# A change to a kernel

A Trainium2 kernel in Tile. Each change is traced through the code before it is run; then its result is given, and at the end why.

## The inputs

From the reference program:

~~~python
kernel_name = 'mk_xattn_ffn_d2_seqx_r4_85f874'
~~~

The reference program's inputs, by name, type and shape:

~~~text
x: float32 [8, 100, 512]
ctx_512: float32 [8, 361, 128]
L0_xattn_Wq: float32 [512, 512]
L0_xattn_Wkv_expand: float32 [1024, 128]
L0_xattn_Wout: float32 [512, 512]
L0_ffn_Wg: float32 [8, 512]
L0_ffn_W1: float32 [8, 352, 512]
L0_ffn_W2: float32 [8, 352, 512]
L0_ffn_W3: float32 [8, 512, 352]
L1_xattn_Wq: float32 [2048, 512]
L1_xattn_w_kc_q: float32 [16, 128, 384]
L1_xattn_w_kc_kv: float32 [16, 128, 128]
L1_xattn_W_qr: float32 [16, 384, 64]
L1_xattn_W_kr: float32 [16, 128, 64]
L1_xattn_Wo: float32 [512, 2048]
L1_ffn_w_gate_up: float32 [2816, 512]
L1_ffn_w_down: float32 [512, 1408]
~~~

## The kernel

This version passes the check below. Parts that the changes do not touch are left out, as marked.

~~~python
import math
from contextlib import ExitStack
import numpy as np
import concourse.bass as bass
import concourse.tile as tile
from concourse import mybir
from concourse.bass import ds, ts
from concourse.masks import make_identity
from concourse._compat import with_exitstack
F32 = mybir.dt.float32
BF16 = mybir.dt.bfloat16
I32 = mybir.dt.int32
AF = mybir.ActivationFunctionType
ALU = mybir.AluOpType
AX = mybir.AxisListType
P = 128
B, S, D = 8, 100, 512
N = B * S
L, DC = 361, 128
KC = D // P
NT = (N + P - 1) // P
ROWS = [min(P, N - t * P) for t in range(NT)]
HALF = N // 2
NH0, HD0 = 16, 32
NE, HE = 8, 352
CAP = 256
W = D + 4
NR = NT * P
HCH = [(0, 128), (128, 128), (256, 96)]
NH1, R1, CQ = 16, 64, 384
LC, LP = 3, 121
NI = 1408
OT, IT = 2 * NI // P, NI // P
LN_EPS = 1e-5
QMAX, QEPS = 127.0, 1e-8
RND = 1.5 * 2.0**23
NEG = -1e30
# ... lines 38 to 45 left out
):
    nc = tc.nc
    def open_pool(name, bufs=1, side="left"):
        guard = tc.tile_pool(name=name, bufs=bufs, side=side)
        pool = guard.__enter__()
        return pool, lambda: guard.__exit__(None, None, None)
    psum = ctx.enter_context(tc.tile_pool(name="psum", bufs=8, space=bass.MemoryType.PSUM))
    keep = ctx.enter_context(tc.tile_pool(name="keep", bufs=1))
    small = ctx.enter_context(tc.tile_pool(name="small", bufs=4))
    rows = ctx.enter_context(tc.tile_pool(name="rows", bufs=2))
    def bank(dtype=F32):
        cols = 512 if dtype == F32 else 1024
        return psum.tile([P, cols], dtype, tag="bank", name="bank")
    turn = [0]
    def evacuate(dst, src):
        turn[0] += 1
        if turn[0] % 2:
            nc.vector.tensor_copy(dst, src)
        else:
            nc.scalar.copy(dst, src)
    ident = keep.tile([P, P], F32, tag="ident", name="ident")
    make_identity(nc, ident)
    ident_bf = keep.tile([P, P], BF16, tag="ident_bf", name="ident_bf")
    nc.vector.tensor_copy(ident_bf, ident)
    ln_eps = keep.tile([P, 1], F32, tag="ln_eps", name="ln_eps")
    nc.vector.memset(ln_eps, LN_EPS)
    SB = NE * CAP // P
# ... lines 73 to 75 left out
    xs = [keep.tile([P, D], F32, tag=f"x{t}", name=f"x{t}") for t in range(NT)]
    def layernorm(t, xn=None):
        r = ROWS[t]
        stats = small.tile([P, 6], F32, tag="stats", name="stats")
        nc.vector.bn_stats(stats[:r], xs[t][:r])
        mv = small.tile([P, 2], F32, tag="mv", name="mv")
        nc.vector.bn_aggr(mv[:r], stats[:r])
        sd = small.tile([P, 1], F32, tag="sd", name="sd")
        nc.scalar.activation(sd[:r], mv[:r, 1:2], AF.Sqrt, bias=ln_eps[:r])
        rstd = small.tile([P, 1], F32, tag="rstd", name="rstd")
        nc.vector.reciprocal(rstd[:r], sd[:r])
        if xn is None:
            xn = rows.tile([P, D], F32, tag="xn", name="xn")
        nc.vector.tensor_scalar(
            xn[:r], xs[t][:r], mv[:r, 0:1], rstd[:r], ALU.subtract, ALU.mult
        )
        return xn
    def layernorm_transposed(xnT):
        for t, r in enumerate(ROWS):
            xn = layernorm(t)
            pt = bank().rearrange("p (c q) -> p c q", c=KC)
            for c in range(KC):
                nc.tensor.transpose(pt[:, c, :r], xn[:r, ts(c, P)], ident[:r, :r])
            evacuate(xnT[:, :, ds(t * P, r)], pt[:, :, :r])
    def quantise(v, q, scale, tmp, r, n):
        amax = small.tile([P, 1], F32, tag="amax", name="amax")
        nc.vector.tensor_reduce(amax[:r], v, AX.X, ALU.max, apply_absolute_value=True)
        nc.vector.tensor_scalar(scale, amax[:r], 1.0 / QMAX, QEPS, ALU.mult, ALU.max)
        inv = small.tile([P, 1], F32, tag="inv", name="inv")
        nc.vector.reciprocal(inv[:r], scale)
        nc.vector.tensor_scalar(tmp, v, inv[:r], RND, ALU.mult, ALU.add)
        nc.vector.tensor_scalar(q, tmp, RND, None, ALU.subtract)
    fold, close_fold = open_pool("fold", side="right")
    ate, close_ate = open_pool("attn0_early", side="right")
    at, close_at = open_pool("attn0")
    atw, close_atw = open_pool("attn0w", bufs=2)
    zeros = at.tile([P, D], F32, tag="zeros", name="zeros")
    nc.gpsimd.memset(zeros, 0.0)
    nobody = at.tile([P, SB, W - D], F32, tag="nobody", name="nobody")
    nc.gpsimd.memset(nobody, 0.0)
    nc.gpsimd.iota(
        nobody[:, :, 3].rearrange("p (e i) -> p e i", e=NE), pattern=[[0, NE], [P, CAP // P]],
        base=NR, channel_multiplier=1, allow_small_or_imprecise_dtypes=True,
    )
    ctx0 = ate.tile([P, B, S], F32, tag="ctx0", name="ctx0")
    wkv_sb = ate.tile([P, 2 * D], F32, tag="wkv", name="wkv_sb")
    wq_sb = ate.tile([P, KC, D], F32, tag="wq", name="wq_sb")
    xnT = ate.tile([P, KC, N], F32, tag="xnT", name="xnT0")
    wout_sb = at.tile([P, KC, D], F32, tag="wout", name="wout_sb")
    def load_x(t):
        nc.sync.dma_start(xs[t][: ROWS[t]], x[ds(t * P, ROWS[t]), :])
    load_x(0)
    nc.sync.dma_start(wkv_sb[:, :D], wkv0[:, :D])
    nc.sync.dma_start(ctx0[:, : B // 2], ctx_t[:, : B // 2, 0:S])
    load_x(1)
    nc.sync.dma_start(wq_sb, wq0.rearrange("(c p) o -> p c o", p=P))
    load_x(2)
    load_x(3)
    nc.sync.dma_start(wkv_sb[:, D:], wkv0[:, D:])
    nc.sync.dma_start(ctx0[:, B // 2 :], ctx_t[:, B // 2 :, 0:S])
    for t in range(4, NT):
        load_x(t)
    nc.sync.dma_start(wout_sb, wout0.rearrange("(c p) o -> p c o", p=P))
    slots_in = x_slot[1 : 1 + NE * CAP, :].rearrange("(n p) d -> p n d", p=P)
    nc.sync.dma_start(slots_in[:, :, :D], zeros.unsqueeze(1).to_broadcast([P, SB, D]))
# ... lines 141 to 145 left out
    mask = at.tile([S, 4, S], BF16, tag="mask", name="mask")
# ... lines 147 to 151 left out
    kT = at.tile([P, KC, N], F32, tag="kT", name="kT")
    oT = at.tile([P, KC, N], F32, tag="oT", name="oT")
    mv0 = at.tile([P, NT, 2], F32, tag="mv0", name="mv0")
    nc.gpsimd.memset(mv0, 1.0)
    sd0 = at.tile([P, NT], F32, tag="sd0", name="sd0")
    rstd0 = at.tile([P, NT], F32, tag="rstd0", name="rstd0")
    mvs = keep.tile([P, NT, 2], F32, tag="mvs", name="mvs")
# ... lines 159 to 163 left out
    def keys(h, o0=0, o1=KC):
        for o in range(o0, o1):
            pk = bank()
            nc.tensor.matmul(
                pk[:, :HALF], wkv_sb[:, ts(o, P)],
                ctx0[:, ds(h * 4, 4), :], start=True, stop=True,
            )
            nc.scalar.copy(kT[:, o, ts(h, HALF)], pk[:, :HALF])
    def token_stats(mvs, t0, t1):
        for t in range(t0, t1):
            r = ROWS[t]
            stats = small.tile([P, 6], F32, tag="stats", name="stats")
            nc.vector.bn_stats(stats[:r], xs[t][:r])
            nc.vector.bn_aggr(mvs[:r, t, :], stats[:r])
    def token_scales(mvs, sds, rstds, t0, t1):
        nc.scalar.activation(sds[:, t0:t1], mvs[:, t0:t1, 1], AF.Sqrt, bias=ln_eps)
        nc.vector.reciprocal(rstds[:, t0:t1], sds[:, t0:t1])
    def token_norm(t):
        r = ROWS[t]
        xn = ate.tile([P, D], F32, tag="xn0", name=f"xn0_{t}", bufs=NT)
        nc.vector.tensor_scalar(
            xn[:r], xs[t][:r], mv0[:r, t, 0:1], rstd0[:r, t : t + 1], ALU.subtract, ALU.mult
        )
        return xn
    def token_columns(t, xn):
        r = ROWS[t]
        pt = bank().rearrange("p (c q) -> p c q", c=KC)
        for c in range(KC):
            nc.tensor.transpose(pt[:, c, :r], xn[:r, ts(c, P)], ident[:r, :r])
        nc.scalar.copy(xnT[:, :, ds(t * P, r)], pt[:, :, :r])
    def queries0(b, n, parts=(0, 1)):
        per = 4 // n
        if parts[0] == 0:
            qT = atw.tile([P, KC, n * S], F32, tag=f"qT{n}", name=f"qT{b}")
# ... lines 198 to 213 left out
    def context_values(b):
        pv = bank()
        nc.tensor.matmul(pv[:S], ctx0[:, b, :], wkv_sb[:, D:], start=True, stop=True)
        v = atw.tile([S, D], F32, tag="v", name=f"v{b}", bufs=4)
        nc.scalar.copy(v, pv[:S])
        return v
    def attn0_scores(b, qT):
# ... lines 221 to 233 left out
        s = atw.tile([S, NH0, S], F32, tag="s", name=f"s{b}")
        mx = atw.tile([S, NH0], F32, tag="mx", name="mx")
        sm = atw.tile([S, NH0], F32, tag="sm", name="sm")
        return sc, s, mx, sm
    def less_max(sc, s, mx, j):
        rows4 = sc[j][:S, : 4 * S].rearrange("p (g k) -> p g k", g=4)
        nc.vector.tensor_reduce(mx[:, ts(j, 4)], rows4, AX.X, ALU.max)
        nc.vector.tensor_tensor(
            s[:, ts(j, 4), :], rows4,
            mx[:, ts(j, 4)].unsqueeze(2).to_broadcast([S, 4, S]), ALU.subtract,
        )
    def exponentials(s, half):
        nc.scalar.activation(s[:, ts(half, 8), :], s[:, ts(half, 8), :], AF.Exp)
    def shares(s, sm, half):
        part = s[:, ts(half, 8), :]
        nc.vector.tensor_reduce(sm[:, ts(half, 8)], part, AX.X, ALU.add)
        rs = atw.tile([S, 8], F32, tag="rs", name="rs")
        nc.vector.reciprocal(rs, sm[:, ts(half, 8)])
        nc.gpsimd.tensor_tensor(part, part, rs.unsqueeze(2).to_broadcast([S, 8, S]), ALU.mult)
    def weights_columns(s):
        pT = atw.tile([S, NH0, S], F32, tag="pT", name="pT")
        for j in range(4):
            pt = bank()
            for g in range(4):
                nc.tensor.transpose(pt[:S, ts(g, S)], s[:, 4 * j + g, :], ident[:S, :S])
            nc.scalar.copy(
                pT[:, ts(j, 4), :], pt[:S, : 4 * S].rearrange("p (g k) -> p g k", g=4)
            )
        return pT
    def attn0_values(b, v, pT):
        po = bank()
        for g in range(4):
            for j in range(4):
                nc.tensor.matmul(
                    po[ds(HD0 * j, HD0), ts(g, S)], v[:, ts(4 * g + j, HD0)],
                    pT[:, 4 * j + g, :], start=True, stop=True,
                )
        nc.scalar.copy(
            oT[:, :, ts(b, S)], po[:, : KC * S].rearrange("p (c q) -> p c q", c=KC)
        )
    QD = D // 4
    def project_part(t, po, lhs, rhs, chunks, c0, c1):
        r = ROWS[t]
        for c in range(c0, c1):
            if r == P:
                nc.tensor.matmul(
                    po[:, :D], lhs[:, c, ds(t * P, r)], rhs[:, c, :],
                    start=(c == 0), stop=(c == chunks - 1),
                )
                continue
            for j in range(4):
                nc.tensor.matmul(
                    po[ds(r * j, r), :QD], lhs[:, c, ds(t * P, r)], rhs[:, c, ts(j, QD)],
                    start=(c == 0), stop=(c == chunks - 1),
                )
    def project_add(t, po):
        r = ROWS[t]
        if r == P:
            nc.vector.tensor_tensor(xs[t], po[:, :D], xs[t], ALU.add)
            return
        for j in range(4):
            cols = xs[t][:r, ts(j, QD)]
            nc.vector.tensor_tensor(cols, po[ds(r * j, r), :QD], cols, ALU.add)
    def project_tile(t, lhs, rhs, chunks):
        po = bank()
        project_part(t, po, lhs, rhs, chunks, 0, chunks)
        project_add(t, po)
    queries_of, halves_of, soft, vals, xn0 = {}, {}, {}, {}, {}
    def first_norm(t0, t1):
        token_stats(mv0, t0, t1)
        token_scales(mv0, sd0, rstd0, t0, t1)
        for t in range(t0, t1):
            xn0[t] = token_norm(t)
    def take_values(*batches):
        for b in batches:
            vals[b] = context_values(b)
    def take_columns(*tiles):
        for t in tiles:
            token_columns(t, xn0.pop(t))
    def begin(b):
        soft[b] = attn0_scores(b, queries_of.pop(b))
        for j in range(2):
            less_max(*soft[b][:3], j)
    def first_half(b, between=lambda: None):
        _, s, mx, sm = soft[b]
        exponentials(s, 0)
        less_max(*soft[b][:3], 2)
        between()
        shares(s, sm, 0)
        less_max(*soft[b][:3], 3)
    def second_half(b, between=lambda: None):
        _, s, _, sm = soft[b]
        exponentials(s, 1)
        between()
        shares(s, sm, 1)
    def columns_of_weights(b):
        return weights_columns(soft.pop(b)[1])
    def finish_batch(b, pT):
        attn0_values(b, vals.pop(b), pT)
    for _ in range(2):
        nc.tensor.matmul(bank()[:, :384], zeros[:, :P], zeros[:, :384], start=True, stop=True)
# ... lines 335 to 355 left out
    for b in range(2, 6):
# ... lines 357 to 367 left out
        elif b == 5:
            queries0(6, 2, (1,))
            take_values(6, 7)
        else:
            take_columns(*{2: (4,), 4: (5, 6)}[b])
        if b < 4:
            project_tile(b - 2, oT, wout_sb, KC)
    close_ate()
    ew, close_ew = open_pool("ew", bufs=2, side="right")
    def load_expert(e):
        a = ew.tile([P, KC, HE], F32, tag="w1", name=f"w1_{e}")
        nc.sync.dma_start(a, w1[e].rearrange("(c p) h -> p c h", p=P))
        b = ew.tile([P, KC, HE], F32, tag="w2", name=f"w2_{e}")
        nc.sync.dma_start(b, w2[e].rearrange("(c p) h -> p c h", p=P))
        c = ew.tile([P, 3, D], F32, tag="w3", name=f"w3_{e}")
        for m, (m0, mr) in enumerate(HCH):
            nc.sync.dma_start(c[:mr, m, :], w3[e, ds(m0, mr), :])
        return a, b, c
    fw, close_fw = open_pool("fold_in", bufs=2, side="right")
    wqf = fold.tile([P, KC, NH1 * R1], F32, tag="wqf", name="wqf")
    gp, close_gp = open_pool("gate", side="right")
    GC = P // KC
    wg_sb = gp.tile([P, KC, GC], F32, tag="wg", name="wg_sb")
    nc.gpsimd.memset(wg_sb, 0.0)
    nc.sync.dma_start(wg_sb[:, :, :NE], wg.rearrange("(c p) e -> p c e", p=P))
    add_up = gp.tile([P, NE], F32, tag="add_up", name="add_up")
# ... lines 394 to 397 left out
    def gate_tile(tag, dtype=F32):
        return gp.tile([P, NT, NE], dtype, tag=tag, name=tag)
    def gate_col(tag, dtype=F32):
        return gp.tile([P, NT], dtype, tag=tag, name=tag)
# ... lines 402 to 406 left out
    before = gp.tile([P, P], BF16, tag="before", name="before")
# ... lines 408 to 412 left out
    ones_bf = gp.tile([P, P], BF16, tag="ones_bf", name="ones_bf")
    nc.gpsimd.memset(ones_bf, 1.0)
    spill = gp.tile([P, 2, NT], F32, tag="spill", name="spill")
# ... lines 416 to 419 left out
    x_all = gp.tile([P, NT, W], F32, tag="x_all", name="x_all")
# ... lines 421 to 440 left out
    def gate_norm(t):
        r = ROWS[t]
        nc.sync.dma_start(x_acc[ds(t * P, r), :], xs[t][:r])
        nc.vector.tensor_scalar(
            x_all[:r, t, :D], xs[t][:r], mvs[:r, t, 0:1], rstd_all[:r, t : t + 1],
            ALU.subtract, ALU.mult,
        )
    def gate_columns(t0, t1):
        xT = at.tile([P, KC, (t1 - t0) * P], F32, tag=f"gT{t0}", name=f"gT{t0}")
        for t in range(t0, t1):
            r = ROWS[t]
            pt = bank().rearrange("p (c q) -> p c q", c=KC)
            for c in range(KC):
                nc.tensor.transpose(pt[:, c, :r], x_all[:r, t, ts(c, P)], ident[:r, :r])
            dst = xT[:, :, ds((t - t0) * P, r)]
            if (t - t0) % 2:
                nc.vector.tensor_copy(dst, pt[:, :, :r])
            else:
                nc.scalar.copy(dst, pt[:, :, :r])
        return xT
    def gate_scores(t0, t1, xT):
        n = sum(ROWS[t0:t1])
        parts = at.tile([P, n], F32, tag=f"parts{t0}", name=f"parts{t0}")
# ... lines 464 to 484 left out
    def rank_choices(t0, t1):
# ... lines 486 to 489 left out
        def over_experts(a):
            return a[:, g].unsqueeze(2).to_broadcast([P, n, NE])
        s = score
        for k in range(2):
            m, top, hot = ms[k], tops[k], hots[k]
            nc.vector.tensor_reduce(m[:, g], s[:, g, :], AX.X, ALU.max)
            nc.vector.tensor_tensor(cand[:, g, :], s[:, g, :], over_experts(m), ALU.is_equal)
            nc.vector.tensor_tensor(cand[:, g, :], cand[:, g, :], rank[:, g, :], ALU.mult)
            nc.vector.tensor_reduce(top[:, g], cand[:, g, :], AX.X, ALU.max)
            nc.vector.tensor_tensor(hot[:, g, :], rank[:, g, :], over_experts(top), ALU.is_equal)
            if k == 1:
# ... lines 501 to 507 left out
        for r, c0, c1 in ((P, t0, full), (ROWS[-1], full, t1)):
            if c0 < c1:
                nc.vector.tensor_tensor(
                    both[:r, c0:c1, :], hots[0][:r, c0:c1, :], hots[1][:r, c0:c1, :], ALU.add
                )
        for t in range(max(t0, 1), t1):
            nc.vector.tensor_tensor(
                earlier[:, t, :], earlier[:, t - 1, :], both[:, t - 1, :], ALU.add
            )
        nc.vector.tensor_scalar(p1[:, g], p2[:, g], 1.0, None, ALU.add)
        nc.vector.reciprocal(p1[:, g], p1[:, g])
        nc.vector.tensor_tensor(p2[:, g], p2[:, g], p1[:, g], ALU.mult)
        nc.vector.tensor_tensor(x_all[:, g, D], p1[:, g], p2[:, g], ALU.subtract)
    def give_slots(t0, t1):
# ... lines 522 to 543 left out
        for t in range(t0, t1):
            r = ROWS[t]
            for k in range(2):
                d = nc.gpsimd.indirect_dma_start(
                    out=x_slot,
                    out_offset=bass.IndirectOffsetOnAxis(ap=to_i[k][:r, t : t + 1], axis=0),
                    in_=x_all[:r, t, :], in_offset=None,
                )
                tc.declare_no_dep(
# ... lines 553 to 555 left out
    def fold_load(i):
        wq_p = fw.tile([P, 2, D], F32, tag="wq_p", name=f"wq_p{i}")
        nc.sync.dma_start(wq_p, wq1[ds(2 * i * P, 2 * P), :].rearrange("(j p) d -> p j d", p=P))
        kq_p = fw.tile([P, 2, CQ // P, P], F32, tag="kq_p", name=f"kq_p{i}")
        qr_p = fw.tile([P, 2, CQ // P, R1], F32, tag="qr_p", name=f"qr_p{i}")
        for j in range(2):
            nc.sync.dma_start(kq_p[:, j], wkcq[2 * i + j].rearrange("(c p) k -> p c k", p=P))
            nc.sync.dma_start(qr_p[:, j], wqr[2 * i + j].rearrange("(c p) r -> p c r", p=P))
        return i, wq_p, kq_p, qr_p
    def fold_first(i, wq_p, kq_p, qr_p):
        pa = bank()
        for j in range(2):
            for c in range(CQ // P):
                nc.tensor.matmul(
                    pa[:, ts(j, R1)], kq_p[:, j, c, :], qr_p[:, j, c, :],
                    start=(c == 0), stop=(c == CQ // P - 1),
                )
        a_p = fw.tile([P, 2 * R1], F32, tag="a_p", name=f"a_p{i}")
        nc.scalar.copy(a_p, pa[:, : 2 * R1])
        return i, wq_p, a_p
    def fold_second(i, wq_p, a_p):
        pb = bank()
        for j in range(2):
            nc.tensor.matmul(
                pb[ds(R1 * j, R1), :], a_p[:, ts(j, R1)], wq_p[:, j, :], start=True, stop=True
            )
        f_p = fw.tile([P, D], F32, tag="f_p", name=f"f_p{i}")
        nc.scalar.copy(f_p, pb)
        return i, f_p
    def fold_third(i, f_p):
        pt = bank()
        for c in range(KC):
            nc.tensor.transpose(pt[:, ts(c, P)], f_p[:, ts(c, P)], ident)
        nc.scalar.copy(wqf[:, :, ts(i, P)], pt.rearrange("p (c r) -> p c r", c=KC))
    def fold_pair(i):
        fold_third(*fold_second(*fold_first(*fold_load(i))))
    pairs_left = list(range(2, NH1 // 2))
    loaded = [fold_load(0), fold_load(1)]
    begin(6)
    po = bank()
    project_part(2, po, oT, wout_sb, KC, 0, 2)
    pT = columns_of_weights(5)
    first_half(6)
    finish_batch(5, pT)
    second_half(6, lambda: token_stats(mvs, 0, 1))
    project_part(2, po, oT, wout_sb, KC, 2, KC)
    project_add(2, po)
    begin(7)
    po = bank()
    project_part(3, po, oT, wout_sb, KC, 0, 2)
    pT = columns_of_weights(6)
    first_half(7)
    finish_batch(6, pT)
    second_half(7, lambda: token_stats(mvs, 1, 2))
    nc.scalar.activation(sd0[:, 0:1], ln_eps, AF.Sqrt)
    project_part(3, po, oT, wout_sb, KC, 2, KC)
    project_add(3, po)
    token_stats(mvs, 2, 4)
    token_scales(mvs, sd_all, rstd_all, 0, 4)
# ... lines 615 to 626 left out
    gate_scores(0, 5, xT)
    po = bank()
    project_part(5, po, oT, wout_sb, KC, 0, KC)
    rank_choices(0, 5)
    give_slots(0, 5)
    part = fold_first(*loaded.pop(0))
    project_add(5, po)
    token_stats(mvs, 5, 6)
    token_scales(mvs, sd_all, rstd_all, 5, 7)
    nc.scalar.activation(sd0[:, 0:1], ln_eps, AF.Exp)
    for t in range(5, 7):
        gate_norm(t)
    part = fold_second(*part)
    xT = gate_columns(5, 7)
    fold_third(*part)
    gate_scores(5, 7, xT)
    part = fold_first(*loaded.pop(0))
    rank_choices(5, 7)
    give_slots(5, 7)
    part = fold_second(*part)
    pn = bank()
    for t in range(NT):
# ... lines 649 to 651 left out
    most = small.tile([P, 1], F32, tag="most", name="most")
    nc.vector.tensor_reduce(most, pn[:, :NE], AX.X, ALU.max)
    spilt = gp.tile([P, 1], I32, tag="spilt", name="spilt")
    nc.vector.tensor_scalar(spilt, most, float(CAP), None, ALU.is_gt)
    for n in range(2):
        loaded.append(fold_load(pairs_left.pop(0)))
    following = fold_first(*loaded.pop(0))
    fold_third(*part)
    fold_third(*fold_second(*following))
    close_atw()
    close_at()
    qw, close_qw = open_pool("qw")
    w1q = qw.tile([P, KC, 2 * NI], BF16, tag="w1q", name="w1q")
    w2q = qw.tile([P, IT, D], BF16, tag="w2q", name="w2q")
    sw = qw.tile([P, OT + KC], F32, tag="sw", name="sw")
    wkr_sb = qw.tile([P, NH1 // 2, DC], F32, tag="wkr", name="wkr_sb")
    cos_sb = qw.tile([LP, LC, DC], F32, tag="cos", name="cos_sb")
    sin_sb = qw.tile([LP, LC, DC], F32, tag="sin", name="sin_sb")
    nc.sync.dma_start(wkr_sb, wkr)
    nc.sync.dma_start(cos_sb, rope_cos)
    nc.sync.dma_start(sin_sb, rope_sin)
    def load_gate_up(n):
        w = qin.tile([P, D], F32, tag="gu", name=f"gu{n}", bufs=GB)
        nc.sync.dma_start(w, wgu[ts(n, P), :])
        return n, w
    def load_down(n):
        w = qin.tile([P, NI], F32, tag="dn", name=f"dn{n}", bufs=1)
        nc.sync.dma_start(w, wdn[ts(n, P), :])
        return n, w
    def quantise_gate_up(n, w):
        q = qin.tile([P, D], BF16, tag="gu_q", name=f"gu_q{n}", bufs=GB)
        quantise(w, q, sw[:, n : n + 1], w, P, D)
        return n, q
    def turn_gate_up(n, q):
        nc.sync.dma_start_transpose(w1q[:, :, ts(n, P)], q)
    def transpose_hidden(q, r, dst):
        for i0, cnt in ((0, 8), (8, IT - 8)):
            pt = bank(BF16).rearrange("p (c q) -> p c q", c=8)
            for i in range(cnt):
                nc.tensor.transpose(pt[:, i, :r], q[:r, ts(i0 + i, P)], ident_bf[:r, :r])
            evacuate(dst[:, ds(i0, cnt), :], pt[:, :cnt, :r])
    def quantise_down(n, w):
        q = qin.tile([P, NI], BF16, tag="dn_q", name=f"dn_q{n}", bufs=1)
        quantise(w, q, sw[:, OT + n : OT + n + 1], w, P, NI)
        return n, q
    def turn_down(n, q):
        nc.sync.dma_start_transpose(w2q[:, :, ts(n, P)], q)
    qin, close_qin = open_pool("weights_in")
    slot_rows, close_slot_rows = open_pool("slot_rows", bufs=2)
    gate_up_left = list(range(OT))
    HC = CAP // P
    GB = 3
    gate_up_in = [load_gate_up(gate_up_left.pop(0)) for _ in range(GB)]
    down_in = load_down(0)
    def quantise_next(turns):
        if gate_up_in:
            turns.append(quantise_gate_up(*gate_up_in.pop(0)))
            if gate_up_left:
                gate_up_in.append(load_gate_up(gate_up_left.pop(0)))
    turns = []
    for _ in range(GB):
        quantise_next(turns)
    in_order.__exit__(None, None, None)
    spills = nc.values_load(spilt[0:1, 0:1], min_val=0, max_val=1)
    with tc.If(spills > 0, preferred_fallthrough_block=False):
        sp, close_sp = open_pool("spill", side="right")
        wts = sp.tile([P, NT, NE], F32, tag="wts", name="wts")
        for k in range(2):
            nc.vector.scalar_tensor_tensor(
                probs[k], slot1[k], 0.0, probs[k], ALU.is_equal, ALU.mult
            )
            nc.vector.tensor_tensor(
                hots[k], hots[k], probs[k].unsqueeze(2).to_broadcast([P, NT, NE]), ALU.mult
            )
        nc.vector.tensor_tensor(wts, hots[0], hots[1], ALU.add)
        for t in range(NT):
            nc.vector.memset(xs[t], 0.0)
        for e in range(NE):
            c3 = sp.tile([P, 3, D], F32, tag="sp3", name=f"sp3_{e}")
            for m, (m0, mr) in enumerate(HCH):
                nc.sync.dma_start(c3[:mr, m, :], w3[e, ds(m0, mr), :])
            for t, r in enumerate(ROWS):
                pt = bank().rearrange("p (c q) -> p c q", c=KC)
                for c in range(KC):
                    nc.tensor.transpose(
                        pt[:, c, :r], x_all[:r, t, ts(c, P)], ident[:r, :r]
                    )
                xT = sp.tile([P, KC, P], F32, tag="spx", name=f"spx{e}_{t}")
                nc.scalar.copy(xT[:, :, :r], pt[:, :, :r])
                hT = sp.tile([P, 3, P], F32, tag="sph", name=f"sph{e}_{t}")
                for m, (m0, mr) in enumerate(HCH):
                    pw = bank()
                    for j, w in enumerate((w1, w2)):
                        a = sp.tile([P, KC, P], F32, tag=f"sp{j}", name=f"sp{j}_{e}_{t}_{m}")
# ... lines 746 to 753 left out
                    s = sp.tile([P, P], F32, tag="sps", name="sps")
# ... lines 755 to 766 left out
        row = sp.tile([P, NT], I32, tag="row", name="row")
        nc.gpsimd.iota(row, pattern=[[P, NT]], base=0, channel_multiplier=1)
        for t, r in enumerate(ROWS):
            nc.gpsimd.indirect_dma_start(
                out=x_acc, out_offset=bass.IndirectOffsetOnAxis(ap=row[:r, t : t + 1], axis=0),
                in_=xs[t][:r], in_offset=None, compute_op=ALU.add,
            )
        close_sp()
    close_gp()
    ff, close_ff = open_pool("ffn0")
    ffw, close_ffw = open_pool("ffn0w", bufs=2)
    def fetch(e):
        got = []
        for i in range(HC):
            xg = slot_rows.tile([P, W], F32, tag="row", name=f"xg{e}_{i}", bufs=4)
            d = nc.sync.dma_start(xg, x_slot[ds(1 + e * CAP + i * P, P), :])
            got.append((xg, d.ins))
        return got
    def choices(e, got):
        gates = []
        for i, (xg, _) in enumerate(got):
            one = ffw.tile([P, 1], F32, tag="one", name=f"one{e}_{i}", bufs=4)
            nc.vector.tensor_scalar(one, xg[:, D + 2 : D + 3], float(NE - e), None, ALU.is_equal)
            gate = ffw.tile([P, 1], F32, tag="gate", name=f"gate{e}_{i}", bufs=4)
            nc.vector.scalar_tensor_tensor(
                gate, xg[:, D : D + 1], one, xg[:, D + 1 : D + 2], ALU.mult, ALU.add
            )
            place = small.tile([P, 1], I32, tag="place", name=f"place{e}_{i}")
            nc.vector.tensor_copy(place, xg[:, D + 3 :])
            gates.append((gate, place))
        return gates
    def columns_of(e, got):
        xgT = ffw.tile([P, KC, CAP], F32, tag="xgT", name=f"xgT{e}")
        for i in range(HC):
            pt = bank().rearrange("p (c q) -> p c q", c=KC)
            for c in range(KC):
                nc.tensor.transpose(pt[:, c, :], got[i][0][:, ts(c, P)], ident)
            if i % 2:
                nc.vector.tensor_copy(xgT[:, :, ts(i, P)], pt)
            else:
                nc.scalar.copy(xgT[:, :, ts(i, P)], pt)
        return xgT
    wo_in = {}
    def load_wo(i0, n):
        for i in range(i0, i0 + n):
            m = i % 3
            if m < 2:
                w = ew.tile([P, KC, HE], F32, tag=f"w{m + 1}", name=f"wo{i}")
                w = w.rearrange("p c h -> p (c h)")
            else:
                w = ew.tile([P, 3, D], F32, tag="w3", name=f"wo{i}")
# ... lines 818 to 820 left out
                w[:, :, :D], wo1[ds(2 * i * P, 2 * P), :].rearrange("(j p) n -> p j n", p=P)
            )
            nc.sync.dma_start(w[:, :, D:], wkckv[2 * i : 2 * i + 2].rearrange("j p c -> p j c"))
            wo_in[i] = w
    slots = {0: fetch(0), 1: fetch(1)}
    behind_slots = tc.issue_after(slots[1][-1][1])
    behind_slots.__enter__()
    in_order = tc.manual_schedule(
        engines={mybir.EngineType.PE, mybir.EngineType.DVE, mybir.EngineType.Activation}
    )
    in_order.__enter__()
    turned = columns_of(0, slots[0])
    gates = choices(0, slots[0])
    for e in range(NE):
        w1_e, w2_e, w3_e = experts.pop(e)
        xgT = turned
        hT = ffw.tile([P, 3, CAP], F32, tag="hT", name=f"hT{e}")
        def gate_and_up(m):
            m0, mr = HCH[m]
            pw = bank()
            for j, w in enumerate((w1_e, w2_e)):
                for c in range(KC):
                    nc.tensor.matmul(
                        pw[:mr, ts(j, CAP)], w[:, c, ds(m0, mr)], xgT[:, c, :],
                        start=(c == 0), stop=(c == KC - 1),
                    )
            s = ffw.tile([P, CAP], F32, tag="silu", name="silu")
            nc.scalar.activation(s[:mr], pw[:mr, :CAP], AF.Silu)
            nc.vector.tensor_tensor(hT[:mr, m, :], s[:mr], pw[:mr, CAP:], ALU.mult)
        slots.pop(e)
        if e + 2 < NE:
            slots[e + 2] = fetch(e + 2)
        part, following = None, []
        gate_and_up(0)
        if loaded:
            part = fold_first(*loaded.pop(0))
            if pairs_left:
                loaded.append(fold_load(pairs_left.pop(0)))
        for t in turns:
            turn_gate_up(*t)
        quantise_next(following)
        quantise_next(following)
        if e:
            if wide:
                turn_down(*wide)
        gate_and_up(1)
        if part:
            part = fold_second(*part)
        wide = None
        if e < KC:
            wide = quantise_down(*down_in)
            if e + 1 < KC:
                down_in = load_down(e + 1)
        gate_and_up(2)
        quantise_next(following)
        turns = following
        if e + 2 < NE:
            experts[e + 2] = load_expert(e + 2)
        else:
            load_wo(3 * (e + 2 - NE), 3)
        if part:
            fold_third(*part)
        if e + 1 < NE:
            turned = columns_of(e + 1, slots[e + 1])
            gates_next = choices(e + 1, slots[e + 1])
        py = [bank() for _ in range(HC)]
        down = [(m, i) for m in range(len(HCH)) for i in range(HC)]
        if e == NE - 1:
            down.sort(key=lambda a: a[1])
        for m, i in down:
            mr = HCH[m][1]
            nc.tensor.matmul(
                py[i], hT[:mr, m, ts(i, P)], w3_e[:mr, m, :], start=(m == 0), stop=(m == 2)
            )
        for i in range(HC):
            gate, place = gates[i]
            y = rows.tile([P, D], F32, tag="xn", name=f"y{e}_{i}")
            if i % 2:
                nc.vector.tensor_scalar(y, py[i], gate, None, ALU.mult)
            else:
                nc.scalar.activation(y, py[i], AF.Copy, scale=gate)
            d = nc.gpsimd.indirect_dma_start(
                out=x_acc, out_offset=bass.IndirectOffsetOnAxis(ap=place[:, 0:1], axis=0),
                in_=y, in_offset=None, compute_op=ALU.add,
            )
            tc.declare_no_dep(
                d.ins, group=f"expert{e}", reason="a token has one slot at most of an expert"
            )
# ... lines 909 to 912 left out
    swT = ff.tile([OT + KC, P], F32, tag="swT", name="swT")
    nc.scalar.copy(swT, pt[: OT + KC, :P])
    nc.sync.dma_start(scale_row, swT)
    behind_slots.__exit__(None, None, None)
    close_ffw()
    close_ff()
    close_slot_rows()
    close_qin()
    for t, r in enumerate(ROWS):
        nc.sync.dma_start(xs[t][:r], x_acc[ds(t * P, r), :])
    vo, close_vo = open_pool("wvo")
    wvo = vo.tile([P, NH1, D], F32, tag="wvo", name="wvo")
    def value_weights(i):
        w = wo_in.pop(i)
        for j in range(2):
            pw = bank()
            nc.tensor.matmul(pw[:, :D], w[:, j, D:], w[:, j, :D], start=True, stop=True)
            if j or i > 5:
                nc.scalar.copy(wvo[:, 2 * i + j, :], pw[:, :D])
            else:
                nc.vector.tensor_copy(wvo[:, 2 * i + j, :], pw[:, :D])
        if i + 6 < NH1 // 2:
            load_wo(i + 6, 1)
    nc.scalar.activation(most, ln_eps, AF.Sqrt)
# ... lines 937 to 939 left out
    value_weights(6)
    normed.append(layernorm(1))
    value_weights(7)
    close_fw()
    close_ew()
    a1, close_a1 = open_pool("attn1")
    kvp, close_kvp = open_pool("context", bufs=2)
    xp, close_xp = open_pool("attn1_x", bufs=2, side="right")
    ctxT = a1.tile([P, NH1, N], F32, tag="ctxT", name="ctxT")
    qr = ctxT[:, NH1 // 2 :, :]
    def context_rows(b):
        kv = kvp.tile([LP, LC, DC], F32, tag="kv", name=f"kv{b}", bufs=1)
        for c in range(LC):
            nc.sync.dma_start(kv[:, c, :], ctx_n[b, ds(c * (LP - 1), LP), :])
        rot = kvp.tile([LP, LC, DC], F32, tag="rot", name=f"rot{b}", bufs=1)
        half = DC // 2
        kvr = kvp.tile([LP, LC, DC], F32, tag="kvr", name=f"kvr{b}")
# ... lines 957 to 966 left out
    def context_columns(b, kvr):
        pt = bank()[:, : LC * LP].rearrange("p (c l) -> p c l", c=LC)
        for c in range(LC):
            nc.tensor.transpose(pt[:, c, :], kvr[:, c, :], ident[:LP, :LP])
        kvT = kvp.tile([P, L], F32, tag="kvT", name=f"kvT{b}")
        nc.scalar.copy(kvT[:, :LP], pt[:, 0, :])
        nc.vector.tensor_copy(
            kvT[:, LP:].rearrange("p (c l) -> p c l", c=LC - 1), pt[:, 1:, 1:]
        )
        return kvT
    def token_rows(t):
        r = ROWS[t]
        xn = normed.pop(0) if normed else layernorm(t)
        pt = bank().rearrange("p (c q) -> p c q", c=KC)
        for c in range(KC):
            nc.tensor.transpose(pt[:, c, :r], xn[:r, ts(c, P)], ident[:r, :r])
        xT = xp.tile([P, KC, P], F32, tag="xT", name=f"xT2_{t}")
        nc.scalar.copy(xT[:, :, :r], pt[:, :, :r])
        return xT
    xT_next = token_rows(0)
    for t, r in enumerate(ROWS):
        xT = xT_next
        for p0 in range(0, NH1 // 2, 4):
            pq = bank().rearrange("p (i q) -> p i q", i=4)
            for i in range(4):
# ... lines 992 to 998 left out
            evacuate(qr[:, ds(p0, 4), ds(t * P, r)], pq[:, :, :r])
    in_order.__exit__(None, None, None)
    kvr, steps = context_rows(0)
    for step in steps:
# ... lines 1003 to 1005 left out
    close_fold()
    a1w, close_a1w = open_pool("attn1w", bufs=2)
    HP = NH1 // 2
    BROWS = NH1 * S
    BTILES = [(k, min(P, BROWS - k)) for k in range(0, BROWS, P)]
    VC = 4 * S
    def queries(b):
        qe = a1w.tile([P, 2, HP * S], F32, tag="qe", name=f"qe{b}")
# ... lines 1014 to 1024 left out
    def scores(qe, kvT, k0, r, odd):
        ps = bank()
        nc.tensor.matmul(ps[:r, :L], qe[:, ds(k0, r)], kvT, start=True, stop=True)
        nm = small.tile([P, 1], F32, tag="nm", name="nm")
        nc.vector.tensor_reduce(nm[:r], ps[:r, :L], AX.X, ALU.max, negate=True)
        e = a1w.tile([P, L], F32, tag="e", name="e", bufs=4)
        sm = small.tile([P, 1], F32, tag="sm1", name="sm1")
        nc.scalar.activation(e[:r], ps[:r, :L], AF.Exp, bias=nm[:r], accum_out=sm[:r])
        rs = small.tile([P, 1], F32, tag="rs1", name="rs1")
        nc.vector.reciprocal(rs[:r], sm[:r])
        (nc.vector if odd else nc.gpsimd).tensor_scalar_mul(e[:r], e[:r], rs[:r])
        return e
    def weights_transposed(e, pT, k0, r):
        pt = bank()[:, : LC * P].rearrange("p (c q) -> p c q", c=LC)
        for c in range(LC):
            nc.tensor.transpose(pt[:LP, c, :r], e[:r, ds(c * (LP - 1), LP)], ident[:r, :r])
        evacuate(pT[:, :, ds(k0, r)], pt[:LP, :, :r])
    def values(b, j, kvr, pT):
        pc = bank()
        for c in range(LC):
            nc.tensor.matmul(
                pc[:, :VC], kvr[:, c, :], pT[:, c, ts(j, VC)], start=(c == 0), stop=(c == LC - 1)
            )
        evacuate(
            ctxT.rearrange("p (i a) q -> p i a q", a=2)[:, ts(j % 2, 4), j // 2, ts(b, S)],
            pc[:, :VC].rearrange("p (i q) -> p i q", i=4),
        )
    late, ready = [], []
    def drain(n):
        while len(late) > n:
            late.pop(0)()
    def behind(b, i, e, kvr, pT):
        k0, r = BTILES[i]
        weights_transposed(e, pT, k0, r)
        while ready:
            values(*ready.pop(0))
        for j in range(NH1 // 4):
            if k0 < (j + 1) * VC <= k0 + r:
                ready.append((b, j, kvr, pT))
    qe = queries(0)
    for b in range(B):
        more = b + 1 < B
        pT = a1w.tile([LP, LC, BROWS], F32, tag="pT", name=f"pT{b}")
        if more:
            kvr_next, steps = context_rows(b + 1)
        for i, (k0, r) in enumerate(BTILES):
            e = scores(qe, kvT, k0, r, i % 2)
            if more and i % 2 and steps:
                steps.pop(0)()
            late.append(lambda a=(b, i, e, kvr, pT): behind(*a))
            drain(3)
            if more and i == (8 if b else 2):
                qe_next = queries(b + 1)
            if more and i == 10:
                kvT_next = context_columns(b + 1, kvr_next)
        if more:
            qe, kvr, kvT = qe_next, kvr_next, kvT_next
    drain(0)
    values(*ready.pop(0))
    close_a1w()
    close_kvp()
    f2, close_f2 = open_pool("ffn1")
    f2w, close_f2w = open_pool("ffn1w", bufs=2)
    swb = f2.tile([P, (OT + KC) * P], F32, tag="swb", name="swb")
    nc.sync.dma_start(
        swb, scale_row.rearrange("n p -> (n p)").unsqueeze(0).to_broadcast([P, (OT + KC) * P])
    )
    def quantised_rows(t):
        r = ROWS[t]
        xn = layernorm(t)
        q = f2w.tile([P, D], BF16, tag="xq", name="xq")
        sx = small.tile([P, 1], F32, tag="sx", name="sx")
        quantise(xn[:r], q[:r], sx[:r], xn[:r], r, D)
        return sx, q
    def columns_of_rows(t, xq):
        r = ROWS[t]
        pt = bank(BF16).rearrange("p (c q) -> p c q", c=8)
        for c in range(KC):
            nc.tensor.transpose(pt[:, c, :r], xq[:r, ts(c, P)], ident_bf[:r, :r])
        xqT = f2w.tile([P, KC, P], BF16, tag="xqT", name="xqT")
        nc.scalar.copy(xqT[:, :, :r], pt[:, :KC, :r])
        return xqT
    def hidden(t, sx, xqT):
        r = ROWS[t]
        hid = f2w.tile([P, NI], F32, tag="hid", name="hid")
        for c0 in range(0, NI, 512):
            n = min(512, NI - c0)
            pg, pu = bank(), bank()
            for pw, off in ((pg, c0), (pu, NI + c0)):
                for c in range(KC):
                    nc.tensor.matmul(
                        pw[:r, :n], xqT[:, c, :r], w1q[:, c, ds(off, n)],
                        start=(c == 0), stop=(c == KC - 1),
                    )
            g = f2w.tile([P, 512], F32, tag="g", name="g")
            nc.vector.scalar_tensor_tensor(
                g[:r, :n], pg[:r, :n], sx[:r], swb[:r, ds(c0, n)], ALU.mult, ALU.mult
            )
            nc.scalar.activation(g[:r, :n], g[:r, :n], AF.Silu)
            u = f2w.tile([P, 512], F32, tag="u", name="u")
            nc.vector.scalar_tensor_tensor(
                u[:r, :n], pu[:r, :n], sx[:r], swb[:r, ds(NI + c0, n)], ALU.mult, ALU.mult
            )
            nc.gpsimd.tensor_tensor(hid[:r, ds(c0, n)], g[:r, :n], u[:r, :n], ALU.mult)
        q = f2w.tile([P, NI], BF16, tag="hq", name="hq")
        sh = small.tile([P, 1], F32, tag="sh", name="sh")
        quantise(hid[:r], q[:r], sh[:r], hid[:r], r, NI)
        return q, sh
    def columns_of_hidden(t, q):
        r = ROWS[t]
        hqT = f2w.tile([P, IT, P], BF16, tag="hqT", name="hqT", bufs=4)
        transpose_hidden(q, r, hqT[:, :, :r])
        return hqT
    def down(t, hqT, sh):
        r = ROWS[t]
        pd = bank()
        for i in range(IT):
            nc.tensor.matmul(
                pd[:r, :D], hqT[:, i, :r], w2q[:, i, :], start=(i == 0), stop=(i == IT - 1)
            )
        y = f2w.tile([P, D], F32, tag="y", name="y")
        nc.vector.scalar_tensor_tensor(
            y[:r], pd[:r, :D], sh[:r], swb[:r, OT * P :], ALU.mult, ALU.mult
        )
        nc.vector.tensor_tensor(y[:r], y[:r], xs[t][:r], ALU.add)
        nc.sync.dma_start(out[ds(t * P, r), :], y[:r])
    rows_q, hidden_q, hidden_T = {}, {}, []
    def finish(kept):
        while len(hidden_T) > kept:
            down(*hidden_T.pop(0))
    order = [NT - 1, *range(NT - 1)]
    for k in range(NT + 2):
        last = order[k - 1] if 1 <= k <= NT else None
        if k < NT:
            po = bank()
            lead = NH1 if k == 1 else 5
            project_part(order[k], po, ctxT, wvo, NH1, 0, lead)
        if k >= 2:
            t = order[k - 2]
            q, sh = hidden_q.pop(t)
            hidden_T.append((t, columns_of_hidden(t, q), sh))
        if k == NT:
            finish(2)
        if last is not None:
            sx, xq = rows_q.pop(last)
            xqT = columns_of_rows(last, xq)
            if k < NT:
                project_part(order[k], po, ctxT, wvo, NH1, lead, max(lead, 9))
            hidden_q[last] = hidden(last, sx, xqT)
        if k < NT:
            project_part(order[k], po, ctxT, wvo, NH1, lead if k == 0 else max(lead, 9), NH1)
            project_add(order[k], po)
            rows_q[order[k]] = quantised_rows(order[k])
        finish(3 if k < NT else 0)
    close_f2w()
    close_f2()
    close_a1()
    close_vo()
    close_qw()
def _rope_tables():
    f = np.float32
    inv_freq = (f(1.0) / f(10000.0) ** (np.arange(0, DC, 2, dtype=f) / f(DC))).astype(f)
    freqs = np.arange(L, dtype=f)[:, None] * inv_freq[None, :]
    sin = np.repeat(np.sin(freqs), 2, axis=-1).astype(f)
    cos = np.repeat(np.cos(freqs), 2, axis=-1).astype(f)
    sin[:, : DC // 2] *= -1
    tables = []
    for a in (cos, sin):
        chunks = np.stack([a[c * (LP - 1) : c * (LP - 1) + LP] for c in range(LC)], axis=1)
        chunks[0, 1:] = 0
        tables.append(np.ascontiguousarray(chunks))
    return tables
def kernel(**inputs):
    import concourse.bacc as bacc
    from concourse.bass_utils import run_bass_kernel_spmd
    a = {k: np.asarray(v) for k, v in inputs.items()}
    cos, sin = _rope_tables()
    ordered = [
        ("x", a["x"].reshape(N, D)),
        ("ctx_n", a["ctx_512"]),
        ("ctx_t", a["ctx_512"].transpose(2, 0, 1)),
        ("rope_cos", cos),
        ("rope_sin", sin),
        ("wq0", a["L0_xattn_Wq"].T),
        ("wkv0", a["L0_xattn_Wkv_expand"].T),
        ("wout0", a["L0_xattn_Wout"].T),
# ... lines 1211 to 1216 left out
        ("wqr", a["L1_xattn_W_qr"]),
        ("wkr", a["L1_xattn_W_kr"].reshape(NH1 // 2, 2, DC, R1).transpose(1, 3, 0, 2).reshape(P, NH1 // 2, DC)),
        ("wkckv", a["L1_xattn_w_kc_kv"]),
        ("wo1", a["L1_xattn_Wo"].T),
# ... lines 1221 to 1225 left out
    for name, v in ordered:
        v = np.ascontiguousarray(v)
        arrays[f"in_{name}"] = v
        args.append(
            nc.dram_tensor(f"in_{name}", v.shape, mybir.dt.from_np(v.dtype), kind="ExternalInput").ap()
        )
    out = nc.dram_tensor("out_y", (N, D), F32, kind="ExternalOutput").ap()
# ... lines 1233 to 1237 left out
~~~

## The check

Each version is built for the chip and then run in the instruction-level simulator with its race detector on. The run must end, and the outputs must be finite and agree with the reference within bounds. A version can fail by a data race, a semaphore race, a deadlock, NaN or inf, wrong values, a read of memory that it has not written, or a refusal by the build. The simulator fills memory that was never written with NaN and refuses most reads of bytes that still belong to an earlier tile. Tile gives a tile its slot at its first write; tiles of one tag take their slots in the order in which the code first writes them, while other ready work may be reordered; a deadlock over slots is found when the kernel is built.

## Change 1, to the kernel above

~~~diff
--- before.py
+++ after.py
@@ -105,6 +105,8 @@
         nc.vector.reciprocal(inv[:r], scale)
         nc.vector.tensor_scalar(tmp, v, inv[:r], RND, ALU.mult, ALU.add)
         nc.vector.tensor_scalar(q, tmp, RND, None, ALU.subtract)
+    def turn_by_dma(dst, q):
+        nc.sync.dma_start_transpose(dst, q)
     fold, close_fold = open_pool("fold", side="right")
     ate, close_ate = open_pool("attn0_early", side="right")
     at, close_at = open_pool("attn0")
@@ -683,7 +685,7 @@
         quantise(w, q, sw[:, n : n + 1], w, P, D)
         return n, q
     def turn_gate_up(n, q):
-        nc.sync.dma_start_transpose(w1q[:, :, ts(n, P)], q)
+        turn_by_dma(w1q[:, :, ts(n, P)], q)
     def transpose_hidden(q, r, dst):
         for i0, cnt in ((0, 8), (8, IT - 8)):
             pt = bank(BF16).rearrange("p (c q) -> p c q", c=8)
@@ -695,7 +697,7 @@
         quantise(w, q, sw[:, OT + n : OT + n + 1], w, P, NI)
         return n, q
     def turn_down(n, q):
-        nc.sync.dma_start_transpose(w2q[:, :, ts(n, P)], q)
+        turn_by_dma(w2q[:, :, ts(n, P)], q)
     qin, close_qin = open_pool("weights_in")
     slot_rows, close_slot_rows = open_pool("slot_rows", bufs=2)
     gate_up_left = list(range(OT))
@@ -703,14 +705,13 @@
     GB = 3
     gate_up_in = [load_gate_up(gate_up_left.pop(0)) for _ in range(GB)]
     down_in = load_down(0)
-    def quantise_next(turns):
+    def quantise_next():
         if gate_up_in:
-            turns.append(quantise_gate_up(*gate_up_in.pop(0)))
+            turn_gate_up(*quantise_gate_up(*gate_up_in.pop(0)))
             if gate_up_left:
                 gate_up_in.append(load_gate_up(gate_up_left.pop(0)))
-    turns = []
     for _ in range(GB):
-        quantise_next(turns)
+        quantise_next()
     in_order.__exit__(None, None, None)
     spills = nc.values_load(spilt[0:1, 0:1], min_val=0, max_val=1)
     with tc.If(spills > 0, preferred_fallthrough_block=False):
@@ -850,30 +851,23 @@
         slots.pop(e)
         if e + 2 < NE:
             slots[e + 2] = fetch(e + 2)
-        part, following = None, []
+        part = None
         gate_and_up(0)
         if loaded:
             part = fold_first(*loaded.pop(0))
             if pairs_left:
                 loaded.append(fold_load(pairs_left.pop(0)))
-        for t in turns:
-            turn_gate_up(*t)
-        quantise_next(following)
-        quantise_next(following)
-        if e:
-            if wide:
-                turn_down(*wide)
+        quantise_next()
+        quantise_next()
         gate_and_up(1)
         if part:
             part = fold_second(*part)
-        wide = None
         if e < KC:
-            wide = quantise_down(*down_in)
+            turn_down(*quantise_down(*down_in))
             if e + 1 < KC:
                 down_in = load_down(e + 1)
         gate_and_up(2)
-        quantise_next(following)
-        turns = following
+        quantise_next()
         if e + 2 < NE:
             experts[e + 2] = load_expert(e + 2)
         else:
@@ -1098,10 +1092,13 @@
         return sx, q
     def columns_of_rows(t, xq):
         r = ROWS[t]
+        xqT = f2w.tile([P, KC, P], BF16, tag="xqT", name="xqT")
+        if t != order[-1]:
+            turn_by_dma(xqT[:, :, :r], xq[:r])
+            return xqT
         pt = bank(BF16).rearrange("p (c q) -> p c q", c=8)
         for c in range(KC):
             nc.tensor.transpose(pt[:, c, :r], xq[:r, ts(c, P)], ident_bf[:r, :r])
-        xqT = f2w.tile([P, KC, P], BF16, tag="xqT", name="xqT")
         nc.scalar.copy(xqT[:, :, :r], pt[:, :KC, :r])
         return xqT
     def hidden(t, sx, xqT):
@@ -1127,13 +1124,16 @@
             )
             nc.gpsimd.tensor_tensor(hid[:r, ds(c0, n)], g[:r, :n], u[:r, :n], ALU.mult)
         q = f2w.tile([P, NI], BF16, tag="hq", name="hq")
-        sh = small.tile([P, 1], F32, tag="sh", name="sh")
+        sh = small.tile([P, 1], F32, tag="sh", name="sh", bufs=8)
         quantise(hid[:r], q[:r], sh[:r], hid[:r], r, NI)
         return q, sh
     def columns_of_hidden(t, q):
         r = ROWS[t]
-        hqT = f2w.tile([P, IT, P], BF16, tag="hqT", name="hqT", bufs=4)
-        transpose_hidden(q, r, hqT[:, :, :r])
+        hqT = f2w.tile([P, IT, P], BF16, tag="hqT", name="hqT", bufs=6)
+        if t != order[-1]:
+            turn_by_dma(hqT[:, :, :r], q[:r])
+        else:
+            transpose_hidden(q, r, hqT[:, :, :r])
         return hqT
     def down(t, hqT, sh):
         r = ROWS[t]
@@ -1155,27 +1155,31 @@
     order = [NT - 1, *range(NT - 1)]
     for k in range(NT + 2):
         last = order[k - 1] if 1 <= k <= NT else None
-        if k < NT:
-            po = bank()
-            lead = NH1 if k == 1 else 5
-            project_part(order[k], po, ctxT, wvo, NH1, 0, lead)
+        lead = NH1 if k == 1 else 11
+        if last is not None:
+            sx, xq = rows_q.pop(last)
+            if last != order[-1]:
+                xqT = columns_of_rows(last, xq)
         if k >= 2:
             t = order[k - 2]
             q, sh = hidden_q.pop(t)
-            hidden_T.append((t, columns_of_hidden(t, q), sh))
+            if t != order[-1]:
+                hidden_T.append((t, columns_of_hidden(t, q), sh))
+        if k < NT:
+            po = bank()
+            project_part(order[k], po, ctxT, wvo, NH1, 0, lead)
         if k == NT:
             finish(2)
+            xqT = columns_of_rows(last, xq)
         if last is not None:
-            sx, xq = rows_q.pop(last)
-            xqT = columns_of_rows(last, xq)
-            if k < NT:
-                project_part(order[k], po, ctxT, wvo, NH1, lead, max(lead, 9))
             hidden_q[last] = hidden(last, sx, xqT)
         if k < NT:
-            project_part(order[k], po, ctxT, wvo, NH1, lead if k == 0 else max(lead, 9), NH1)
+            project_part(order[k], po, ctxT, wvo, NH1, lead, NH1)
             project_add(order[k], po)
             rows_q[order[k]] = quantised_rows(order[k])
-        finish(3 if k < NT else 0)
+        if k == NT + 1:
+            hidden_T.append((order[-1], columns_of_hidden(order[-1], q), sh))
+        finish(4 if k < NT else 0)
     close_f2w()
     close_f2()
     close_a1()
~~~

### Trace

1. Hunks in order.
 - `turn_by_dma(dst, q)` is new and wraps `nc.sync.dma_start_transpose`.
 - `turn_gate_up` and `turn_down` now go through it (w1q, w2q, tags gu_q and dn_q).
 - `quantise_next` loses its list and turns each block at once; the first three turns move before the `tc.If`.
 - The expert loop drops `turns`, `following` and `wide`; `turn_down` follows `quantise_down` directly.
 - `columns_of_rows`: xqT is written by DMA unless `t == order[-1]`.
 - `sh` gets bufs=8 and `hqT` bufs=6; `columns_of_hidden` uses DMA unless the tile is last.
 - The closing loop is reordered, lead is 11, and finish keeps 4.

2. Are the weight turns still complete? OT = 2*1408/128 = 22. Three blocks are turned before the loop, then three per expert: e=0 takes 3..5, e=5 takes 18..20, e=6 takes 21, after which `if gate_up_in:` is false. Each block writes its own `ts(n, P)` columns of w1q. Down blocks n=0..3 are turned at e=0..3, with `load_down(e + 1)` under `e + 1 < KC`. All 22 and 4 column blocks are written.

3. Can the earlier turns deadlock over slots? gu and gu_q have 3 slots, dn and dn_q one. Block 3 needs gu_q slot 0, whose last reader is turn 0, which is now earlier than before. `load_down(1)` needs dn slot 0, last used by quantise_down(0), already written above it. The turn on the SP queue waits for DVE, which waits for loads and turns placed earlier. Every wait points back in the code, so there is no cycle. `tc.issue_after` opens after the first three turns, so they gain no edge to a later fetch.

4. Do two transposing streams meet? The Trainium skill's DMA page warns that transposes of different streams corrupt each other. Every transpose goes through `nc.sync`; the Pool DMAs in the printed lines are plain indirect ones. One stream remains.

5. Are the new transposes legal? The source xq is BF16 [r,512] and the destination xqT is [128,4,r]; for hidden it is [r,1408] to [128,11,r]. NT=7 and ROWS are six of 128 and one of 32. The DMA page asks for a 2-byte dtype, an SBUF destination, a partition count that is a multiple of 16 and 32-byte alignment. The counts 128 and 32 satisfy this; destinations start at column 0 of their tile, and chunk steps are 256 bytes. The r=32 case leaves columns 32..127 unwritten.

6. Are those columns read? `hidden` uses `xqT[:, c, :r]` and `down` uses `hqT[:, i, :r]`. Both stop at r. Orientation matches w1q: element [p,c,q] is source [q,128c+p], as `nc.tensor.transpose` with `ts(c, P)` gave.

7. Loop by hand; order = [6,0,1,2,3,4,5].
 - k=0: project_part(6, 0..11), then 11..16, add, rows_q[6].
 - k=1: last=6, xqT by DMA; lead=16, all of tile 0 projected; hidden(6); empty range 16..16; add; rows_q[0].
 - k=2: last=0, xqT by DMA; hidden_q.pop(6), hqT by DMA; project 1 over 0..11; hidden(0); 11..16; add.
 - k=6: last=4; t=3 appended.
 - k=7: last=5 is skipped at the top; t=4 appended; finish(2); `xqT = columns_of_rows(last, xq)` takes the PE path; hidden(5); finish(0).
 - k=8: q, sh = hidden_q.pop(5); nothing appended there; `if k == NT + 1` appends it by PE; finish(0).

 Every tile reaches `down` once.

8. Could xqT be stale or `order` unbound? For k=1..6 xqT is set in the same trip before hidden; at k=7 it is set under `k == NT`. `order` is assigned before the first call of the closures.

9. Live slots. After k=5, hidden_T holds 6,0,1,2. At k=6 it becomes 5 entries, hidden(4) adds a sixth sh, then finish(4) pops tile 6. At k=7 there are again 5 before finish(2). The most is 5 of 6 hqT and 6 of 8 sh. hq has 2 slots: hidden(k) writes one while the previous is read by its DMA. xq and sx live one trip, inside 2 and 4.

10. PSUM. po stays open over hidden, as `project_part(order[k], po, ..., lead, NH1)` closes it afterwards. hidden uses pairs pg, pu that are evacuated within each 512 chunk, so eight banks suffice. Start is at c=0 only and stop at 15; for r=32 the four groups sit in different quadrants. At k=7 there is no po.

11. Space in ffn1, bytes per partition (small tiles padded to 32): keep about 15264, small 1792, rows 4096, qw 41088, wvo 32768, ctxT 51200, swb 13312. f2w: xq 2048, xqT 2048, hid 11264, g 4096, u 4096, hq 5632, hqT 6*2816=16896, y 4096, sum 50176. The total is 209696 against about 208 KiB. xp must be closed before `close_fold()` on the same right side. About 3 KiB is left, less unseen keep and small tiles.

12. Does small's growth hurt elsewhere? In attn1: 146208 up to ctxT, kvp 9088, a1w 12800+5888+38400=57088, total 212384. That leaves about 608 with the extra four sh slots counted. The passing code fit there with 128 more, so unseen tiles are bounded by about 736, which settles step 11: ffn1 keeps at least about 2.5 KiB. In attn1 itself only 128 bytes (16 unpadded) are added; the sum does not show an overflow, though unseen constants keep the margin open.

13. Races: each new DMA reads a tile that DVE wrote and writes a pool tile that PE reads; Tile issues those waits. Removed PE transposes take only their own evacuations with them.

14. Weighing: no ordering, slot or shape fault follows. The riskiest new access is the 32-row transpose into `hqT[:, :, :r]`, closed by 32 being a multiple of 16 and by `hqT[:, i, :r]` in `down`. The remaining doubt is the narrow SBUF margin. The forecast is a pass.

Verdict before the run: it passes the check (chance of passing: 77 in 100).

### Result

The version passed the check.

## Why change 1 passed

A near version deadlocked:

~~~text
DeadlockException: Deadlock detected!
Tile sh_9337 (needed by I-9340, InstTensorScalarPtr from kernel.py::103) is waiting for a slot of tag 'sh' (without tag= or offset=, a tile's tag is its name) of pool 'small' (bufs=4); all of that tag's slots are held by sh_8946, sh_9040, sh_9139, sh_9238.
If the tiles on a line above must be live at the same time, raise bufs= for their tag or give some of them another tag.
  line 1237, in kernel: with tile.TileContext(nc) as tc:
~~~

From that version to this one:

~~~diff
--- before.py
+++ after.py
@@ -1125,5 +1125,5 @@
             nc.gpsimd.tensor_tensor(hid[:r, ds(c0, n)], g[:r, :n], u[:r, :n], ALU.mult)
         q = f2w.tile([P, NI], BF16, tag="hq", name="hq")
-        sh = small.tile([P, 1], F32, tag="sh", name="sh")
+        sh = small.tile([P, 1], F32, tag="sh", name="sh", bufs=8)
         quantise(hid[:r], q[:r], sh[:r], hid[:r], r, NI)
         return q, sh
~~~

The easiest break is the `sh` tag. `finish(4 if k < NT else 0)` keeps one entry more. At k=5 `hidden_T` holds tiles 6, 0, 1, 2, and `hidden` for tile 3 then needs a fifth `sh`. At k=6 it needs a sixth, before `finish(4)` reaches `down` for tile 6. `bufs=8` covers six.

The near version lacks only that argument. Its message names the tag `sh`, four holders and a waiter needed by an `InstTensorScalarPtr`, which fits the write of `scale` in `quantise`: the fifth tile.

The old kernel also wrote a fifth `sh` at k=5 with four slots. There `finish(3)` put `down` for tile 6 in the same trip; its bank follows those of `project_part`, of the PE transposes and of `hidden(3)` in that trip, none of which needs the fifth `sh`, so it could run early and free a slot.

Now that `down` comes one trip later. The likely cycle is: the `inv` of `hidden(3)` waits for `sh`; `quantised_rows(4)` takes its `inv` after it; `hidden(4)` needs those rows; and the `bank` for `down` follows those of `hidden(4)`. The message prints only the `sh` link. The rule that first writes of one tag keep code order is the stated Tile rule.

`hqT` peaks at five of six. The chip was not run.

The trace in hindsight. Step 9 decided it: "The most is 5 of 6 hqT and 6 of 8 sh" recounts correctly. It did not say that four slots would deadlock; the near run shows that.

Step 11 is false in "keep about 15264": the printed `keep` tiles, padded to 32 bytes, are 512 + 256 + 32 + 14336 + 64 = 15200. Its total becomes 209632. Step 12 inherits this: "212384" becomes 212320; against about 212,800, "about 608" becomes about 500 and "about 736" about 630; the 2.5 KiB bound stays.

Step 14 put the most risk on the 32-row transpose rather than on `sh`. Steps 11 and 12 rested partly on left-out lines; the pass settles that space sufficed in the build.

To carry over. When a change defers the consumer of a queued result by a trip, recount every tag carried with it, small scale tiles included, at the write before the drain, and check whether that consumer can still run ahead of the blocked write.
